# A change to a kernel

A Trainium2 kernel in raw Bass. Each change is traced through the code before it is run; then its result is given, and at the end why.

## The inputs

The reference program's inputs, by name, type and shape:

~~~text
x: float32 [2, 1024, 256]
ctx_1024: float32 [2, 154, 256]
fside_Bx16xSxS2_0: float32 [2, 16, 1024, 154]
mask_Bx16xSxS2_bk1: bool [2, 16, 1024, 154]
L0_attn_W_to: float32 [128, 256]
L0_attn_log_decay: float32 [64]
L0_attn_frequencies: float32 [64]
L0_attn_W_from: float32 [256, 128]
L0_attn_ln1_g: float32 [256]
L0_attn_ln1_b: float32 [256]
L0_attn_ln3_g: float32 [256]
L0_attn_ln3_b: float32 [256]
L0_attn_W_ffn1: float32 [1024, 256]
L0_attn_b_ffn1: float32 [1024]
L0_attn_W_ffn2: float32 [256, 1024]
L0_attn_b_ffn2: float32 [256]
L0_xattn_Wq: float32 [256, 256]
L0_xattn_bq: float32 [256]
L0_xattn_Wk: float32 [256, 256]
L0_xattn_bk: float32 [256]
L0_xattn_Wv: float32 [256, 256]
L0_xattn_bv: float32 [256]
L0_xattn_Wo: float32 [256, 256]
L0_xattn_bo: float32 [256]
L0_ffn_w1: float32 [1024, 256]
L0_ffn_conv_w: float32 [1024, 1, 3]
L0_ffn_conv_b: float32 [1024]
L0_ffn_w2: float32 [256, 1024]
L1_attn_Q: float32 [64, 256, 16]
L1_attn_K: float32 [64, 256, 16]
L1_attn_V: float32 [64, 256, 16]
L1_attn_W: float32 [256, 64, 16]
L1_xattn_q_weights: float32 [256, 16, 64]
L1_xattn_k_weights: float32 [256, 16, 64]
L1_xattn_v_weights: float32 [256, 16, 64]
L1_xattn_g_weights: float32 [256, 16, 64]
L1_xattn_g_bias: float32 [16, 64]
L1_xattn_o_weights: float32 [16, 64, 256]
L1_xattn_o_bias: float32 [256]
L1_ffn_w_gate: float32 [768, 256]
L1_ffn_w_up: float32 [768, 256]
L1_ffn_w_down: float32 [256, 768]
~~~

## The kernel

This version passes the check below. Parts that the changes do not touch are left out, as marked.

~~~python
from contextlib import ExitStack
import numpy as np
import concourse.bass as bass
from concourse import mybir
F32 = mybir.dt.float32
F32R = mybir.dt.float32r
BF16 = mybir.dt.bfloat16
U8 = mybir.dt.uint8
ALU = mybir.AluOpType
ACT = mybir.ActivationFunctionType
AX = mybir.AxisListType
P = 128
B, S, D = 2, 1024, 256
N = B * S
NT = N // P
BT = S // P
# ... lines 17 to 35 left out
class Stage:
    def __init__(self, prog, name, n=1, fence=True):
        self.prog, self.name, self.n, self.fence = prog, name, n, fence
        self.queue = {e: [] for e in ENGINES}
        self.signals = dict.fromkeys(ENGINES, 0)
        prog.stages.append(self)
        self.debug = {}
    def step(self, eng, fn, *waits, mark=None):
        self.queue[eng].append((waits, fn, None, mark))
        self.signals[eng] += 1
        return Token(self, eng, self.signals[eng])
    def join(self):
        for e in ENGINES:
            self.queue[e].append((dict(self.signals), None, None, "join"))
    def group(self, name):
        return Group(self.prog.sem(name), self)
    def dma(self, eng, group, fn, *waits):
        group.count += 1
        self.queue[eng].append((waits, fn, group, None))
    def pe(self, fn, *w):
        return self.step("pe", fn, *w)
    def act(self, fn, *w):
        return self.step("act", fn, *w)
    def dve(self, fn, *w, mark=None):
# ... lines 60 to 70 stand in the diff
            second[k]()
            k += 1
        if later:
            later.pop(0)()
class Program:
    def __init__(self, nc, ctx):
        self.nc, self.ctx, self.stages, self.names = nc, ctx, [], 0
        self.progress = {e: self.sem("progress_" + e) for e in ENGINES}
        self.alone = {e: self.sem("alone_" + e) for e in ENGINES}
    def sem(self, name):
        self.names += 1
        return self.ctx.enter_context(self.nc.semaphore(f"{name}_{self.names}"))
    def emit(self):
        base = dict.fromkeys(ENGINES, CREDIT)
        for s in self.stages:
# ... lines 86 to 88 left out
            s.end = dict(base)
# ... lines 90 to 93 left out
    def run(self, name, eng):
        eng.sem_inc(self.progress[name], CREDIT)
        before = None
        for s in self.stages:
            if before is not None:
                for other in ENGINES:
                    if before.end[other] > CREDIT:
                        eng.wait_ge(self.progress[other], before.end[other])
            before = s
# ... lines 103 to 109 left out
    def body(self, name, eng, s, i):
        waited = {}
        held = False
# ... lines 113 to 119 left out
        for waits, fn, group, mark in s.queue[name]:
# ... lines 121 to 129 left out
            for w in waits:
                if w is None:
                    continue
                if isinstance(w, Arrival):
                    eng.wait_ge(w.sem, 16 * w.count(i))
                    held = held or s.n > 1
                    continue
                if isinstance(w, Group):
                    here = w.stage is s
                    value = 16 * w.count * ((i + 1) if here else w.stage.n)
                    if waited.get(id(w)):
                        continue
                    waited[id(w)] = True
                    held = held or here
                    eng.wait_ge(w.sem, value)
                    continue
                here = w.stage is s
                key = (w.eng, w.lag, here)
                at = w.idx if here else w.stage.base[w.eng] + (w.stage.n - 1) * w.stage.signals[w.eng] + w.idx
                if waited.get(key, -1) >= at:
                    continue
                waited[key] = at
                if here:
                    assert w.lag <= 0 or s.base[w.eng] > s.signals[w.eng] * w.lag
                    at = s.base[w.eng] + (i - w.lag) * s.signals[w.eng] + w.idx
                    held = True
                eng.wait_ge(self.progress[w.eng], at)
                if name == "sp" and here and s.n > 1:
                    eng.sem_inc(self.alone[name], 1)
            if held and s.n > 1 and (name in ("pool", "sp") or mark == "alone"):
                eng.sem_inc(self.alone[name], 1)
            held = False
            last = fn(eng, i)
            s.debug[name] = last
            if group is None:
# ... lines 165 to 167 left out
def build(nc, a, out):
    ctx = ExitStack()
    with ctx:
        ctx.enter_context(nc.allow_non_contiguous_dma(reason="small vectors, read as columns"))
        pr = Program(nc, ctx)
# ... lines 173 to 176 left out
        def cols(t, start, n):
            return t[:, bass.ds(start, n)]
        PS = ctx.enter_context(nc.psum_tensor("PS", [P, 8, 512], F32))
        X = sb("X", [P, NT * D])
# ... lines 181 to 186 left out
        xs = sb("xs", [P, D])
        st6 = sb("st6", [P, 6])
        mv = sb("mv", [P, 2])
        rstd = sb("rstd", [P, 2])
        s0 = Stage(pr, "constants")
        g_x = s0.group("load_x")
        s0.dma("sp", g_x, lambda e, i: e.dma_start(X[:, :].rearrange("p (t d) -> p t d", d=D),
# ... lines 194 to 200 left out
        s0.dve(lambda e, i: e.tensor_copy(r[:, :], X[:, 0:D]), g_x)
        def flip(st, src, dst, waits=(), banks=(6, 7), split=4):
# ... lines 203 to 206 left out
            for n, k in enumerate(range(0, len(src), split)):
# ... lines 208 to 211 left out
                def tr(e, i, part=part, ps=ps, width=width):
# ... lines 213 to 215 left out
                t = st.pe(tr, *waits, read.get(bank))
                d = dst[n]
                cp = (lambda e, i, d=d, ps=ps, m=len(part), w=width: e.copy(d, ps[0:w, 0:m * P])) if n % 2 else \
                     (lambda e, i, d=d, ps=ps, m=len(part), w=width: e.tensor_copy(d, ps[0:w, 0:m * P]))
                read[bank] = st.act(cp, t) if n % 2 else st.dve(cp, t)
                last = (last or []) + [read[bank]]
            return last
        def stats(st, src, t):
            t = st.dve(lambda e, i: e.bn_stats(st6[:, :], src), t)
# ... lines 225 to 242 stand in the diff
            scale, turn, held = norm_steps(st, t, tile)
            scale()
            turn()
            return held["end"]
        sc = ExitStack()
        with sc:
            W1T = sb("W1T", [P, DC, 4 * D], scope=sc)
            W2T = sb("W2T", [P, 8, D], scope=sc)
# ... lines 251 to 259 left out
            with lo:
# ... lines 261 to 264 left out
                st = Stage(pr, "spectral weights")
# ... lines 266 to 288 left out
                t = st.dve(lambda e, i: e.tensor_scalar(par[:, 14:15], par[:, 13:14], float(np.pi / 2), None, ALU.add), t)
# ... lines 290 to 298 left out
            def affine_flip(st, t, tile, g, dst):
                t = stats(st, r[:, :], t)
                t = st.dve(lambda e, i: e.tensor_scalar(xs[:, :], r[:, :], mv[:, 0:1], rstd[:, 1:2], ALU.subtract, ALU.mult), t)
                def tr(e, i):
                    for c in range(DC):
                        m = e.transpose(PS[:, 7, c * P:(c + 1) * P], xs[:, c * P:(c + 1) * P], ident[:, :])
                    return m
                t = st.pe(tr, t)
                for c in range(DC):
                    st.act(lambda e, i, c=c: e.activation(dst[:, c, bass.ds(tile(i) * P, P)], PS[:, 7, c * P:(c + 1) * P], ACT.Identity,
                                                          scale=lnc[:, g + c:g + c + 1], bias=lnc[:, g + 2 + c:g + 3 + c]), t)
            st = Stage(pr, "first norm", NT)
            t = st.dve(lambda e, i: e.tensor_copy(r[:, :], cols(X, i * D, D)))
            affine_flip(st, t, lambda i: i, 0, XT)
            st = Stage(pr, "spectral input")
            for k in range(2):
# ... lines 315 to 323 left out
                ti = st.act(lambda e, i, k=k, sl=sl: e.mul(vr[:, sl], PS[:, 2 + k, :], par[:, 10:11]), t)
                tr_ = st.act(lambda e, i, k=k, sl=sl: e.mul(vi[:, sl], PS[:, k, :], par[:, 11:12]), t)
                st.dve(lambda e, i, k=k, sl=sl: e.scalar_tensor_tensor(vr[:, sl], PS[:, k, :], par[:, 9:10], vr[:, sl], ALU.mult, ALU.add), tr_)
                st.dve(lambda e, i, k=k, sl=sl: e.scalar_tensor_tensor(vi[:, sl], PS[:, 2 + k, :], par[:, 9:10], vi[:, sl], ALU.mult, ALU.add), tr_)
# ... lines 328 to 331 left out
            st = Stage(pr, "recurrence setup")
            t = st.pool(lambda e, i: e.memset(sq[:, :, :], 0.0))
            first = sq[:, 0, :].rearrange("p (t k) -> p t k", k=6)
            second = sq[:, 1, :].rearrange("p (t k) -> p t k", k=6)
            for dst, col in ((first[:, :, 0], 8), (first[:, :, 3], 8), (second[:, :, 0], 12), (second[:, :, 3], 7)):
                t = st.dve(lambda e, i, dst=dst, col=col: e.tensor_scalar(dst, dst, par[:, col:col + 1], None, ALU.add), t)
            st = Stage(pr, "recurrence", S // C)
            t = None
            for v, slot in ((vr, 2), (vi, 5)):
                t = st.dve(lambda e, i, v=v, slot=slot: e.tensor_copy(second[:, 0:C, slot], cols(v, i * C, C)))
            for k in range(C):
                d0 = bass.AP(sq, 6 * k + 5, [[2 * W, P], [-1, 6]])
                d1 = bass.AP(sq, W + 6 * k, [[2 * W, P], [1, 6]])
                t = st.dve(lambda e, i, d0=d0, d1=d1: e.tensor_tensor_scan(nx[:, :], d0, d1, 0.0, ALU.mult, ALU.add), t)
                o = bass.AP(sq, 6 * k + 7, [[2 * W, P], [W, 2], [3, 2]])
                t = st.dve(lambda e, i, o=o: e.tensor_scalar(o, bass.AP(nx, 2, [[6, P], [0, 2], [3, 2]]), 10.0, -10.0, ALU.min, ALU.max), t)
            st.dve(lambda e, i: e.tensor_copy(cols(vr, i * C, C), second[:, 1:C + 1, 1]), t, mark="alone")
            st.dve(lambda e, i: e.tensor_copy(cols(vi, i * C, C), second[:, 1:C + 1, 4]), t)
            st.dve(lambda e, i: e.tensor_copy(sq[:, :, 1:5:3], sq[:, :, 6 * C + 1:6 * C + 5:3]), t)
            zs = sb("zs", [P, P], scope=sc)
            for b in range(B):
                st = Stage(pr, "from spectrum", BT)
# ... lines 354 to 356 left out
                t = st.dve(lambda e, i, b=b: e.scalar_tensor_tensor(r[:, :], PS[:, 0, 0:D], 0.1, cols(X, (i + b * BT) * D, D), ALU.mult, ALU.add), t)
                st.pool(lambda e, i, b=b: e.tensor_tensor(cols(X, (i + b * BT) * D, D), cols(X, (i + b * BT) * D, D), r[:, :], ALU.add), t)
                affine_flip(st, t, lambda i, b=b: i + b * BT, 4, XT)
            hT = sb("hT", [P, 8, 512], scope=sc)
            b2s = sb("b2s", [P, D], scope=sc)
            st = Stage(pr, "bias")
            st.dve(lambda e, i: e.tensor_scalar(b2s[:, :], b2r[:, :], 0.1, None, ALU.mult))
            st = Stage(pr, "gelu network", N // 512)
            free, made = [None] * 3, []
            for k in range(8):
# ... lines 367 to 370 left out
                t = st.pe(mm, free[k % 3])
                free[k % 3] = st.act(lambda e, i, k=k: e.activation(hT[:, k, :], PS[:, k % 3, :], ACT.Gelu, bias=b1c[:, k:k + 1]), t)
            made = free[7 % 3]
            t = None
            for q in range(4):
# ... lines 376 to 380 left out
                tx = st.pool(lambda e, i, q=q: e.tensor_tensor(cols(X, (i * 4 + q) * D, D), cols(X, (i * 4 + q) * D, D), b2s[:, :], ALU.add), t)
                t = st.dve(lambda e, i, q=q: e.scalar_tensor_tensor(r[:, :], PS[:, 4, 0:D], 0.1, cols(X, (i * 4 + q) * D, D), ALU.mult, ALU.add), t, tx)
                t = norm(st, t, lambda i, q=q: i * 4 + q)
        KT = S2 - P
        ctxT = sb("ctxT", [P, DC, B * S2])
        with ExitStack() as lo:
            cm = sb("cm", [P, B, D], scope=lo)
            ct = sb("ct", [P, B, D], scope=lo)
            st = Stage(pr, "context")
# ... lines 390 to 403 left out
        def cross(name, dv, WQ, WK, WV, WO, load, qcol, kcol, vrow, orow, gate=None, bias=None, mask=None, qscale=1.0):
            hp = P // dv
            M = H // hp
            with ExitStack() as sc:
# ... lines 408 to 414 left out
                sS = sb(name + "S", [P, H, S2], scope=sc)
# ... lines 416 to 420 left out
                PT = sb(name + "PT", [P, 20, P], scope=sc)
                yT = sb(name + "yT", [P, M, P], scope=sc)
                if gate:
                    gT = sb(name + "gT", [P, M, P], scope=sc)
                if bias is not None:
                    bs = sb(name + "bs", [P, H, S2], scope=sc)
                    mk = sb(name + "mk", [P, H, S2], U8, scope=sc)
                st = Stage(pr, name + " setup")
                st.pool(lambda e, i: e.memset(Pt[:, :, :], 0.0))
                st.dve(lambda e, i: e.tensor_reduce(hm[:, :], ident[:, :].rearrange("p (h k) -> p h k", h=hp), AX.X, ALU.add))
                def batch(b):
                    st = Stage(pr, name + " keys")
# ... lines 433 to 435 left out
                    for m in range(M):
# ... lines 437 to 441 left out
                        if kcol is None:
# ... lines 443 to 448 left out
                    for k in range(0, E, 512):
# ... lines 450 to 461 left out
                        for j in range(hp):
                            n = nh // hp
                            dst = Vm[:, h0 + j:h0 + nh:hp, j * dv:(j + 1) * dv]
                            src = PS[:, bank, 0:w].rearrange("p (m j v) -> p m j v", j=hp, v=dv)[:, :, j, :]
                            if vrow is None:
                                st.dve(lambda e, i, dst=dst, src=src: e.tensor_copy(dst, src), t, zv)
                            else:
                                vb = vrow[:, 0:w].rearrange("p (m j v) -> p m j v", j=hp, v=dv)[:, :, j, :]
                                st.dve(lambda e, i, dst=dst, src=src, vb=vb: e.tensor_tensor(dst, src, vb, ALU.add), t, zv)
                        for h in range(h0, h0 + nh):
                            blk = h // 4 if dv == 16 else h // hp
                            j = h % 4
                            dst = Vt[32 * j:32 * j + KT, blk, (h % hp) * dv:(h % hp + 1) * dv]
                            src = PS[0:KT, bank + 1, (h - h0) * dv:(h - h0 + 1) * dv]
                            if vrow is None:
                                st.act(lambda e, i, dst=dst, src=src: e.copy(dst, src), t, zt)
                            else:
                                vb = vrow[0:KT, h * dv:(h + 1) * dv]
                                st.dve(lambda e, i, dst=dst, src=src, vb=vb: e.tensor_tensor(dst, src, vb, ALU.add), t, zt)
                    arrived = {}
                    def fetch(st, tile, group, *waits):
                        st.dma("sp", group, lambda e, i: e.dma_start(bs[:, :, :], bias[b, :, bass.ds(tile(i) * P, P), :].rearrange("h q k -> q h k")), *waits)
                        st.dma("sp", group, lambda e, i: e.dma_start(mk[:, :, :], mask[b, :, bass.ds(tile(i) * P, P), :].rearrange("h q k -> q h k")), *waits)
                    halves = range((M + 3) // 4)
                    def project(st, tile, W, dst, hf, bank, evac, *waits):
                        ms = list(range(hf * 4, min(M, hf * 4 + 4)))
                        def mm(e, i):
                            for q, m in enumerate(ms):
                                for c in range(DC):
# ... lines 491 to 503 stand in the diff
                            tq[hf] = project(st, tile, WQ, qT, hf, 0, ev, tq.get(hf - 1))
                        pieces = [(m, j, min(3, hp - j)) for m in range(M) for j in range(0, hp, 3)]
                        def scores(n, m, j, w):
                            bank = 1 + n % 3
                            h0 = m * hp + j
                            src = PS[:, bank, 0:w * S2]
                            own = sS[:, h0:h0 + w, :]
                            t = st.pe(lambda e, i: e.matmul(src, qT[:, m, :], Kbd[:, m, j * S2:(j + w) * S2], start=True, stop=True), tq[m // 4], free[n % 3])
                            if bias is not None:
                                bb = bs[:, h0:h0 + w, :].rearrange("p h k -> p (h k)")
                                t = free[n % 3] = last["bias"] = st.dve(lambda e, i: e.tensor_tensor(own.rearrange("p h k -> p (h k)"), src, bb, ALU.add), t, ready)
                                src3 = own
                            else:
                                src3 = src.rearrange("p (h k) -> p h k", h=w)
                            t = st.dve(lambda e, i: e.tensor_reduce(nm[:, h0:h0 + w], src3, AX.X, ALU.max, negate=True), t)
                            for h in range(w):
                                te = st.act(lambda e, i, h=h: e.activation(sS[:, h0 + h, :], src3[:, h, :], ACT.Exp, bias=nm[:, h0 + h:h0 + h + 1], accum_out=sm[:, h0 + h:h0 + h + 1]), t)
                            if bias is None:
# ... lines 522 to 527 stand in the diff
                            if mask is not None:
                                t = last["mask"] = st.dve(lambda e, i: e.tensor_tensor(sS[:, h0:h1, :], sS[:, h0:h1, :], mk[:, h0:h1, :], ALU.mult), t, ready)
                            rb = lambda w: bass.AP(rl, h0, [[H, P], [1, 8], [0, w]])
                            st.pool(lambda e, i: e.tensor_tensor(Pm[:, h0:h1, :], sS[:, h0:h1, 0:P], rb(P), ALU.mult), t, tr_, flipped)
                            st.pool(lambda e, i: e.tensor_tensor(Pt[:, h0:h1, 0:KT], sS[:, h0:h1, P:S2], rb(KT), ALU.mult), t, tr_, flipped)
                        steps = []
                        for n, (m, j, w) in enumerate(pieces):
                            if j == 0 and m % 4 == 0:
                                steps.append(lambda m=m: queries(m // 4))
                            steps.append(lambda n=n, m=m, j=j, w=w: scores(n, m, j, w))
                            if m * hp + j + w in (8, H):
                                steps.append(lambda h0=m * hp + j + w - 8: normalise(h0))
# ... lines 540 to 547 stand in the diff
                        def turn(n):
                            bank = 4 + n % 2
                            srcs = [Pm[:, 4 * n + q, :] if n < 4 else Pt[:, 4 * q:4 * q + 4, :].rearrange("p h k -> p (h k)") for q in range(4)]
                            def tr(e, i):
                                for q, x in enumerate(srcs):
                                    y = e.transpose(PS[:, bank, q * P:(q + 1) * P], x, ident[:, :])
                                return y
                            t = st.pe(tr, free.get(bank))
                            if n == 4:
                                carry["flipped"] = t
                            dst = PT[:, 4 * n:4 * n + 4, :].rearrange("p n q -> p (n q)")
                            if n % 2:
                                free[bank] = st.act(lambda e, i: e.copy(dst, PS[:, bank, :]), t)
                            else:
                                free[bank] = st.dve(lambda e, i: e.tensor_copy(dst, PS[:, bank, :]), t)
                            pts.append(free[bank])
                        def values(hf):
                            bank = 4 + hf
                            def pv(e, i):
                                for q, m in enumerate(range(hf * 4, min(M, hf * 4 + 4))):
                                    o = PS[:, bank, q * P:(q + 1) * P]
                                    for j in range(hp):
                                        e.matmul(o, Vm[:, m * hp + j, :], PT[:, m * hp + j, :], start=j == 0, stop=False)
                                    if dv == 16:
                                        for t4 in (2 * m, 2 * m + 1):
                                            x = e.matmul(o, Vt[:, t4, :], PT[:, 16 + t4, :], start=False, stop=t4 == 2 * m + 1)
                                    else:
                                        x = e.matmul(o, Vt[:, m, :], PT[:, 16 + m // 2, :], start=False, stop=True)
                                return x
                            t = st.pe(pv, *pts)
                            ms = slice(hf * 4, min(M, hf * 4 + 4))
                            w = (ms.stop - ms.start) * P
                            dst = yT[:, ms, :].rearrange("p m q -> p (m q)")
                            if gate:
                                ty.append(st.dve(lambda e, i: e.tensor_tensor(dst, PS[:, bank, 0:w], gT[:, ms, :].rearrange("p m q -> p (m q)"), ALU.mult), t, tg[hf]))
                            else:
                                ty.append(st.dve(lambda e, i: e.tensor_copy(dst, PS[:, bank, 0:w]), t))
                        def out_():
                            T = lambda i: tile(i) + b * BT
                            tx = st.pool(lambda e, i: e.tensor_tensor(cols(X, T(i) * D, D), cols(X, T(i) * D, D), orow[:, :], ALU.add))
                            def oproj(e, i):
# ... lines 589 to 601 stand in the diff
                        fetch(st, lambda i: 0, gb)
                        more = lambda st, tile: lambda *t: fetch(st, tile, gb, *t)
                        at = lambda count: Arrival(gb, count)
# ... lines 605 to 619 stand in the diff
            wT = {k: sb("x0" + k + "T", [P, DC, D], scope=sc) for k in ("Wq", "Wk", "Wv", "Wo")}
            raw = {k: sb("x0" + k, [P, DC, D], scope=sc) for k in ("Wq", "Wk", "Wv", "Wo")}
            colv = sb("x0col", [P, 6], scope=sc)
            bvr = sb("x0bv", [P, D], scope=sc)
            bor = sb("x0bo", [P, D], scope=sc)
            st = Stage(pr, "cross attention 0 weights")
            g = st.group("load_cross0")
            for k in raw:
# ... lines 628 to 636 left out
            cross("x0", 16, lambda c, m: wT["Wq"][:, c, m * P:(m + 1) * P], lambda c, m: wT["Wk"][:, c, m * P:(m + 1) * P],
                  lambda c, k, w: wT["Wv"][:, c, :], lambda m: wT["Wo"][:, m, :], None, colv[:, 4:6], colv[:, 2:4], bvr, bor, qscale=0.25)
# ... lines 639 to 641 left out
        def ternary_network(sc):
# ... lines 643 to 647 left out
            with ExitStack() as lo:
# ... lines 649 to 651 left out
                st = Stage(pr, "ternary weights")
# ... lines 653 to 659 left out
                for n in range(2):
# ... lines 661 to 664 left out
                    t = st.dve(lambda e, i, n=n: e.tensor_scalar(wj[:, :], wr[n][:, :], wsc[:, 4 + n:5 + n], MAGIC, ALU.mult, ALU.add), t)
                    t = st.dve(lambda e, i, n=n: e.tensor_scalar(wj[:, :], wj[:, :], MAGIC + 1, MAGIC - 1, ALU.min, ALU.max), t)
                    prev = t = st.dve(lambda e, i, n=n: e.tensor_scalar(wi[n][:, :], wj[:, :], MAGIC, None, ALU.subtract), t)
# ... lines 668 to 691 left out
            def first_product(b):
                st = Stage(pr, "ternary first product", BT)
                T = lambda i, b=b: i + b * BT
                t = st.dve(lambda e, i: e.tensor_reduce(am[:, :], cols(X, T(i) * D, D), AX.X, ALU.max, apply_absolute_value=True))
                ts, td = row_scale(st, t, s4, am[:, :], wsc[:, 2:3], 0, None)
                t = st.dve(lambda e, i: e.tensor_scalar(r[:, :], cols(X, T(i) * D, D), s4[:, 2:3], MAGIC, ALU.mult, ALU.add), ts)
                t = st.dve(lambda e, i: e.tensor_scalar(xi[:, :], r[:, :], MAGIC, None, ALU.subtract), t)
                def tr(e, i):
# ... lines 700 to 702 left out
                tt = st.pe(tr, t)
# ... lines 704 to 706 left out
                for hf in range(2):
                    def mm(e, i, hf=hf):
                        for q in range(4):
                            k = hf * 4 + q
                            for c in range(DC):
                                m = e.matmul(PS[:, hf, q * P:(q + 1) * P], w1i[:, c, k * P:(k + 1) * P], xiT[:, c, :], start=c == 0, stop=c == DC - 1)
                        return m
                    t = st.pe(mm, ti)
                    st.dve(lambda e, i, hf=hf, b=b: e.tensor_tensor(hb[:, hf * 4:hf * 4 + 4, b, bass.ds(1 + i * P, P)], PS[:, hf, :].rearrange("p (k q) -> p k q", q=P),
# ... lines 716 to 722 left out
            def second_product(b):
                st = Stage(pr, "convolution", S // 512)
                free = [None, None]
                for k in range(EC):
                    y = cv[:, k % 2, :]
                    t = st.act(lambda e, i, k=k, y=y, b=b: e.activation(y, hb[:, k, b, bass.ds(1 + i * 512, 512)], ACT.Identity, scale=cw[:, k, 1:2], bias=cw[:, k, 3:4]), free[k % 2])
                    t = st.dve(lambda e, i, k=k, y=y, b=b: e.scalar_tensor_tensor(y, hb[:, k, b, bass.ds(i * 512, 512)], cw[:, k, 0:1], y, ALU.mult, ALU.add), t)
                    t = st.dve(lambda e, i, k=k, y=y, b=b: e.scalar_tensor_tensor(y, hb[:, k, b, bass.ds(2 + i * 512, 512)], cw[:, k, 2:3], y, ALU.mult, ALU.add), t)
                    ts = free[k % 2] = st.act(lambda e, i, k=k, y=y: e.activation(hs[:, k, :], y, ACT.Silu), t)
                t = ts
                tprev = None
                def tile(q, t, tprev):
                    qs = slice(q * P, (q + 1) * P)
                    def tr(e, i, qs=qs):
                        for k in range(EC):
                            m = e.transpose(PS[:, k // 4, (k % 4) * P:(k % 4 + 1) * P], hs[:, k, qs], ident[:, :])
                        return m
                    t = st.pe(tr, t, tprev)
                    t = st.dve(lambda e, i: e.tensor_reduce(am[:, :], PS[:, 0:2, :], AX.XY, ALU.max, apply_absolute_value=True), t)
                    ts, td = row_scale(st, t, s5[:, q, :], am[:, :], wsc[:, 3:4], 0, None)
                    t = spread(st, ts, s5[:, q, 2:3], 5)
                    t = st.act(lambda e, i: e.copy(rsb[:, :], PS[:, 5, 0:P]), t)
                    t = st.dve(lambda e, i, qs=qs: e.tensor_tensor(hm_[:, :, :], hs[:, :, qs], bass.AP(rsb, 0, [[P, P], [0, EC], [1, P]]), ALU.mult), t)
                    t = st.dve(lambda e, i: e.tensor_scalar(hq[:, :, :], hm_[:, :, :], MAGIC, MAGIC, ALU.add, ALU.subtract), t)
                    def mm(e, i):
                        for k in range(EC):
                            m = e.matmul(PS[:, 4, 0:D], hq[:, k, :], w2i[:, k, :], start=k == 0, stop=k == EC - 1)
                        return m
                    t = st.pe(mm, t)
                    T = lambda i, b=b, q=q: i * 4 + q + b * BT
                    t = st.dve(lambda e, i, q=q, T=T: e.scalar_tensor_tensor(r[:, :], PS[:, 4, 0:D], s5[:, q, 3:4], cols(X, T(i) * D, D), ALU.mult, ALU.add), t)
                    return norm(st, t, T)
# ... lines 755 to 761 left out
        def causal_attention(sc):
            YT = sb("YT", [P, HP, S], scope=sc)
            WzT = sb("WzT", [P, HP, D], scope=sc)
            ys = sb("ys", [P, HP, P], scope=sc)
            def output(b):
                st = Stage(pr, "causal output", BT)
                T = lambda i: i + b * BT
# ... lines 769 to 774 left out
                t = st.dve(lambda e, i: e.scalar_tensor_tensor(r[:, :], PS[:, 0, 0:D], 1.0 / 16, cols(X, T(i) * D, D), ALU.mult, ALU.add), t)
                norm(st, t, T)
            with ExitStack() as inner:
                wqkv = [sb(f"w{k}T", [P, DC, H * 64], scope=inner) for k in "qkv"]
                with ExitStack() as lo:
# ... lines 780 to 782 left out
                    st = Stage(pr, "causal weights")
# ... lines 784 to 788 left out
                    def prep(k, c, hf, bank):
                        v = raw[k][:, :].rearrange("q (d h) -> q h d", h=H)
                        def tr(e, i):
                            for q in range(8):
                                m = e.transpose(PS[:, bank, q * 64:(q + 1) * 64], v[:, hf * 8 + q, c * P:(c + 1) * P], ident[0:64, 0:64])
                            return m
                        t = st.pe(tr, g, used.get(bank))
                        dst = wqkv[k][:, c, hf * 512:(hf + 1) * 512]
                        used[bank] = (st.act(lambda e, i: e.copy(dst, PS[:, bank, :]), t) if bank % 2 else
                                      st.dve(lambda e, i: e.tensor_copy(dst, PS[:, bank, :]), t))
                    for n, (k, c, hf) in enumerate((k, c, hf) for k in range(3) for c in range(DC) for hf in range(2)):
                        prep(k, c, hf, n % 4)
# ... lines 801 to 806 left out
                for s in range(2):
                    sets.append({
# ... lines 809 to 813 left out
                        "V": sb(f"V{s}", [P, BT, P], scope=inner),
                    })
                vT = sb("vT", [P, S], scope=inner)
                nmx = sb("nmx", [P, 2, BT, 2], scope=inner)
                nm16 = sb("nm16", [P, 2, BT], scope=inner)
# ... lines 819 to 823 left out
                st = Stage(pr, "causal setup")
# ... lines 825 to 832 left out
                def prepare(st, b, pair, u, carry):
                    free = {6: carry.get(6), 7: carry.get(7)}
                    read = carry.get("read" + u["name"])
                    turn = [0]
# ... lines 837 to 839 left out
                    def bank_():
                        turn[0] += 1
                        return 6 + turn[0] % 2
                    def weights():
                        for k in range(3):
                            tw.append(st.act(lambda e, i, k=k: e.copy(wp[:, k, :, :], wqkv[k][:, :, bass.ds(pair(i) * P, P)]), carry.get("projected")))
                    def project(k, blk):
# ... lines 847 to 852 left out
                        t = carry["projected"] = st.pe(mm, tw[k], free[bank])
                        if k == 2:
                            free[bank] = done["v", blk] = st.act(lambda e, i: e.copy(vT[:, sl], PS[:, bank, :]), t, carry.get("turned"))
                            return
                        for h in range(2):
                            src = PS[h * 64:h * 64 + 64, bank, :]
                            if k == 0:
                                for half in range(2):
                                    th = st.act(lambda e, i, h=h, half=half, src=src: e.copy(u["qhi"][half * 64:half * 64 + 64, h, sl], src), t, read)
                                free[bank] = done["q", blk] = st.dve(lambda e, i, h=h, src=src: e.tensor_tensor(
                                    u["q2"][0:64, h, sl], src, u["qhi"][h * 64:h * 64 + 64, h, sl].bitcast(F32), ALU.subtract), th, read)
                            else:
                                th = st.act(lambda e, i, h=h, src=src: e.copy(u["khl"][0:64, h, sl], src), t, read)
                                th = st.act(lambda e, i, h=h, src=src: e.copy(u["k2"][0:64, h, sl], src), t, read)
                                free[bank] = done["k", blk] = st.dve(lambda e, i, h=h, src=src: e.tensor_tensor(
                                    u["khl"][64:P, h, sl], src, u["khl"][0:64, h, sl].bitcast(F32), ALU.subtract), th, read)
                    def values_(hf):
                        bank = bank_()
                        def tr(e, i):
                            for q in range(4):
                                m = e.transpose(PS[:, bank, q * P:(q + 1) * P], vT[:, (hf * 4 + q) * P:(hf * 4 + q + 1) * P], ident[:, :])
                            return m
                        t = carry["turned"] = st.pe(tr, done["v", hf], free[bank])
                        free[bank] = carry["values"] = st.act(lambda e, i: e.copy(u["V"][:, hf * 4:hf * 4 + 4, :].rearrange("p j v -> p (j v)"), PS[:, bank, :]), t, read)
                    def maximum(h, qt, part):
# ... lines 878 to 885 left out
                        t = st.pe(mm, done["q", qt // 4], done["k", part], free[bank])
                        done["m", h] = free[bank] = st.dve(lambda e, i: e.tensor_reduce(nmx[:, h, qt, part:part + 1], PS[:, bank, 0:k1 - k0], AX.X, ALU.max, negate=True), t, carry.get(("nmx", h)))
                    def maxima(h):
                        bank = bank_()
                        t = carry["nmx", h] = st.dve(lambda e, i: e.tensor_reduce(nm16[:, h, :], nmx[:, h, :, :], AX.X, ALU.min), done["m", h], carry.get(("nm16", h)))
                        t = carry["nm16", h] = st.pe(lambda e, i: e.transpose(PS[0:BT, bank, 0:P], nm16[:, h, :], ident[:, :]), t, free[bank])
                        free[bank] = carry["maxima"] = st.dve(lambda e, i: e.tensor_tensor(
                            u["q2"][64:64 + BT, h, :].rearrange("p (t q) -> p t q", q=P),
                            bass.AP(PS, bank * 512, [[8 * 512, BT], [0, BT], [1, P]]), bass.AP(ident, 0, [[P, BT], [1, BT], [0, P]]), ALU.mult), t, read)
                        carry[6], carry[7] = free[6], free[7]
                    out_ = [lambda: (weights(), project(0, 0))]
                    out_ += [lambda k=k, blk=blk: project(k, blk) for k, blk in ((1, 0), (2, 0), (0, 1), (1, 1), (2, 1))]
                    out_ += [lambda hf=hf: values_(hf) for hf in range(2)]
                    for h in range(2):
                        out_ += [lambda h=h, qt=qt, part=part: maximum(h, qt, part) for qt in range(BT) for part in range(1 + (qt >= 4))]
                        out_.append(lambda h=h: maxima(h))
                    return out_
                def attend(st, b, pair, u, carry):
                    free = carry.setdefault("free", [None] * 4)
                    used = carry.setdefault("used", [[] for _ in range(6)])
                    ready = [carry.get("maxima"), carry.get("values")]
                    summed = carry.setdefault("summed", {})
                    held = {}
                    sums = {}
                    def scores(qb, j, n):
                        c0 = max(0, (j - 4 * qb) * P)
                        q0, q1 = qb * 512 + c0, (qb + 1) * 512
                        for h in range(2):
# ... lines 914 to 923 left out
                            t = st.pe(mm, free[bank], *ready)
                            t = free[bank] = held[h] = st.act(lambda e, i, bank=bank, slot=slot: e.activation(px[:, slot, o], PS[:, bank, o], ACT.Exp, scale=1.0 / 256), t, *used[slot])
                            dst, src = sp_[:, qb, h, o], px[:, slot, o]
                            used[slot] = []
                        return [held[0], held[1]]
                    def add(qb, j, n, ts):
                        c0 = max(0, (j - 4 * qb) * P)
                        for h in range(2):
                            adder = (st.pool, st.dve)[h]
                            slot, before = 2 * (n % 3) + h, 2 * ((n - 1) % 3) + h
                            dst, src, one = sp_[:, qb, h, c0:512], px[:, slot, c0:512], px[:, before, c0:512]
                            if j == 0 and qb == 0:
                                sums[h] = adder(lambda e, i, h=h, slot=slot: e.tensor_copy(sp_[:, 0, h, 0:P], px[:, slot, 0:P]), ts[h], summed.get(0))
                                used[slot].append(sums[h])
                            elif j == 1:
                                sums[h] = adder(lambda e, i, dst=dst, src=src, one=one: e.tensor_tensor(dst, one, src, ALU.add), ts[h], summed.get(qb))
# ... lines 940 to 944 left out
                    def values(qb, j, n, ts, first):
                        c0 = max(0, (j - 4 * qb) * P)
                        def mm(e, i):
                            for h in range(2):
                                m = e.matmul(PS[h * 64:(h + 1) * 64, 4, c0:512], u["V"][:, j, h * 64:(h + 1) * 64], px[:, 2 * (n % 3) + h, c0:512],
                                             start=j == 0, stop=j == 4 * qb + 3, skip_group_check=True)
                            return m
                        t = st.pe(mm, *ts, first)
                        for h in range(2):
                            used[2 * (n % 3) + h].append(t)
                        return t
                    state = {"n": carry.get("n", 0), "y": carry.get("y")}
                    waiting = []
                    def turn(qb, j):
                        ts = scores(qb, j, state["n"])
                        if waiting:
                            add(*waiting[-1])
                        waiting.append((qb, j, state["n"], ts))
                        if len(waiting) > 2:
                            values(*waiting.pop(0), state["y"])
                        state["n"] += 1
                    def close(qb):
                        add(*waiting[-1])
                        while waiting:
                            ty = values(*waiting.pop(0), state["y"])
# ... lines 970 to 974 left out
                        dst = lambda i: YT[:, bass.ds(pair(i), 1), qb * 512:(qb + 1) * 512].rearrange("p o q -> p (o q)")
# ... lines 976 to 989 left out
                    out_ = []
# ... lines 991 to 1012 left out
        def cross_attention_1(sc):
# ... lines 1014 to 1025 left out
            cross("x1", 64, lambda c, m: w["q"][:, c, m * P:(m + 1) * P], lambda c, m: w["k"][:, c, m * P:(m + 1) * P],
                  lambda c, k, n: w["v"][:, c, k:k + n], lambda m: wo[:, m, :], None, None, None, None, bor,
                  gate=(lambda c, m: w["g"][:, c, m * P:(m + 1) * P], gcol),
# ... lines 1029 to 1033 left out
        def swiglu_network(sc):
            wT = {k: sb(f"f{k}T", [P, DC, IC * P], scope=sc) for k in ("gate", "up")}
# ... lines 1036 to 1089 left out
            free = [None] * 4
# ... lines 1091 to 1172 left out
~~~

## The check

Each version is built for the chip and then run in the instruction-level simulator with its race detector on. The run must end, and the outputs must be finite and agree with the reference within bounds. A version can fail by a data race, a semaphore race, a deadlock, NaN or inf, wrong values, a read of memory that it has not written, or a refusal by the build. The simulator fills memory that was never written with NaN and refuses most reads of bytes that still belong to an earlier tile.

## Change 1, to the kernel above

~~~diff
--- before.py
+++ after.py
@@ -60,11 +60,11 @@
         return self.step("dve", fn, *w, mark=mark)
     def pool(self, fn, *w):
         return self.step("pool", fn, *w)
-def weave(first, second, spare=0, later=()):
+def weave(first, second, lead=0, spare=0, later=()):
     n, m = len(first), len(second)
     i = k = 0
     while i < n or k < m:
-        if k >= m or (i < n and i * m <= k * (n - spare)):
+        if k >= m or (i < n and (i - lead) * m <= k * (n - spare - lead)):
             first[i]()
             i += 1
         else:
@@ -225,18 +225,18 @@
             t = st.dve(lambda e, i: e.bn_aggr(mv[:, :], st6[:, :]), t, mark="alone")
             t = st.pool(lambda e, i: e.tensor_scalar(rstd[:, 0:1], mv[:, 1:2], 1e-5, None, ALU.add), t)
             return st.pool(lambda e, i: e.tensor_tensor(rstd[:, 1:2], rstd[:, 0:1], neghalf[:, :], ALU.pow), t)
-        def norm_steps(st, t, tile):
+        def norm_steps(st, t, tile, turned=lambda: None):
             held = {}
             def scale():
                 s = stats(st, r[:, :], t() if callable(t) else t)
-                held["t"] = s = st.dve(lambda e, i: e.tensor_scalar(xs[:, :], r[:, :], mv[:, 0:1], rstd[:, 1:2], ALU.subtract, ALU.mult), s)
+                held["t"] = s = st.dve(lambda e, i: e.tensor_scalar(xs[:, :], r[:, :], mv[:, 0:1], rstd[:, 1:2], ALU.subtract, ALU.mult), s, turned())
                 st.pool(lambda e, i: e.tensor_copy(cols(X, tile(i) * D, D), xs[:, :]), s)
             def turn():
                 def tr(e, i):
                     for c in range(DC):
                         m = e.transpose(PS[:, 7, c * P:(c + 1) * P], xs[:, c * P:(c + 1) * P], ident[:, :])
                     return m
-                s = st.pe(tr, held["t"])
+                s = held["turned"] = st.pe(tr, held["t"])
                 held["end"] = st.act(lambda e, i: e.copy(XT[:, :, bass.ds(tile(i) * P, P)], PS[:, 7, 0:D].rearrange("p (c q) -> p c q", c=DC)), s)
             return scale, turn, held
         def norm(st, t, tile):
@@ -491,13 +491,15 @@
                                     x = e.matmul(PS[:, bank, q * P:(q + 1) * P], W(c, m), XT[:, c, bass.ds((tile(i) + b * BT) * P, P)], start=c == 0, stop=c == DC - 1)
                             return x
                         t = st.pe(mm, *waits)
+                        if evac is None:
+                            return st.act(lambda e, i: e.mul(dst[:, ms[0]:ms[-1] + 1, :].rearrange("p m q -> p (m q)"), PS[:, bank, 0:len(ms) * P], qscale), t)
                         for q, m in enumerate(ms):
                             r_ = st.act(lambda e, i, q=q, m=m: evac(e, dst[:, m, :], PS[:, bank, q * P:(q + 1) * P], m), t)
                         return r_
                     def probabilities(st, tile, carry, ready=None, after=None):
                         tq, free, last = {}, [None] * 3, {}
                         if qcol is None:
-                            ev = lambda e, d, s, m: e.mul(d, s, qscale)
+                            ev = None
                         else:
                             ev = lambda e, d, s, m: e.activation(d, s, ACT.Identity, scale=qscale, bias=qcol[:, m:m + 1])
                         def queries(hf):
@@ -522,6 +524,8 @@
                                 free[n % 3] = te
                             last["exp"] = te
                         def normalise(h0):
+                            while carry["turns"]:
+                                carry["turns"].pop(0)()
                             h1 = h0 + 8
                             t, flipped = last["exp"], carry["flipped"]
                             tr_ = st.dve(lambda e, i: e.reciprocal(rl[:, h0:h1], sm[:, h0:h1]), t)
@@ -540,8 +544,8 @@
                         if after:
                             steps.append(lambda: after(last["bias"], last["mask"]))
                         return steps
-                    def result(st, tile, carry):
-                        free, pts, tg, ty, left = {}, [], {}, [], {}
+                    def result(st, tile, carry, before=None):
+                        free, pts, tg, ty = {}, [], {}, []
                         def gates(hf):
                             WG, gcol = gate
                             tg[hf] = project(st, tile, WG, gT, hf, 6, lambda e, d, s, m: e.activation(d, s, ACT.Sigmoid, bias=gcol[:, m:m + 1]), tg.get(hf - 1))
@@ -589,13 +593,28 @@
                                 for m in range(M):
                                     x = e.matmul(PS[:, 7, D:2 * D], yT[:, m, :], WO(m), start=m == 0, stop=m == M - 1)
                                 return x
-                            t = st.pe(oproj, *ty)
-                            left["t"] = st.dve(lambda e, i: e.tensor_tensor(r[:, :], PS[:, 7, D:2 * D], cols(X, T(i) * D, D), ALU.add), t, tx)
-                        scale, flipx, _ = norm_steps(st, lambda: left["t"], lambda i: tile(i) + b * BT)
-                        nothing = lambda: None
-                        return [lambda n=n: turn(n) for n in range(5)] + ([lambda hf=hf: gates(hf) for hf in halves] if gate else []) + \
-                            [lambda hf=hf: values(hf) for hf in halves] + \
-                            [out_, scale, nothing, nothing, flipx]
+                            t = st.pe(oproj, *ty, carry.get("copied"))
+                            carry["r"] = st.dve(lambda e, i: e.tensor_tensor(r[:, :], PS[:, 7, D:2 * D], cols(X, T(i) * D, D), ALU.add), t, tx, carry.get("scaled"))
+                        carry["turns"] = [lambda n=n: turn(n) for n in range(5)]
+                        def next_turn():
+                            if carry["turns"]:
+                                carry["turns"].pop(0)()
+                        steps = [next_turn] * 5 + ([lambda hf=hf: gates(hf) for hf in halves] if gate else []) + \
+                            [lambda hf=hf: values(hf) for hf in halves] + [out_]
+                        if before:
+                            scale, flipx = settle(st, before, carry)
+                            steps.insert(1, scale)
+                            steps.insert(5, flipx)
+                        return steps
+                    def settle(st, tile, carry):
+                        scale, flipx, held = norm_steps(st, lambda: carry.get("r"), lambda i: tile(i) + b * BT, lambda: carry.get("turned"))
+                        def first():
+                            scale()
+                            carry["scaled"] = held["t"]
+                        def second():
+                            flipx()
+                            carry["turned"], carry["copied"] = held["turned"], held["end"]
+                        return first, second
                     st = Stage(pr, name + " first tile")
                     if bias is not None:
                         gb = st.group(name + "_bias_and_mask")
@@ -605,15 +624,20 @@
                     else:
                         more = lambda st, tile: None
                         at = lambda count: None
-                    weave(probabilities(st, lambda i: 0, {"flipped": None}, at(lambda i: 2), more(st, lambda i: 1)), [])
-                    st = Stage(pr, name + " attention", BT - 2)
+                    weave(probabilities(st, lambda i: 0, {"flipped": None, "turns": []}, at(lambda i: 2), more(st, lambda i: 1)), [])
+                    st = Stage(pr, name + " second tile")
                     carry = {}
-                    weave(result(st, lambda i: i, carry), probabilities(st, lambda i: i + 1, carry, at(lambda i: 2 * i + 4), more(st, lambda i: i + 2)))
+                    weave(result(st, lambda i: 0, carry), probabilities(st, lambda i: 1, carry, at(lambda i: 4), more(st, lambda i: 2)), lead=2)
+                    st = Stage(pr, name + " attention", BT - 3)
+                    carry = {}
+                    weave(result(st, lambda i: i + 1, carry, lambda i: i), probabilities(st, lambda i: i + 2, carry, at(lambda i: 2 * i + 6), more(st, lambda i: i + 3)), lead=2, spare=0)
                     st = Stage(pr, name + " last tiles")
                     carry = {}
-                    weave(result(st, lambda i: BT - 2, carry), probabilities(st, lambda i: BT - 1, carry, at(lambda i: 2 * BT)))
+                    weave(result(st, lambda i: BT - 2, carry, lambda i: BT - 3), probabilities(st, lambda i: BT - 1, carry, at(lambda i: 2 * BT)), lead=2)
                     st = Stage(pr, name + " last tile")
-                    weave(result(st, lambda i: BT - 1, {}), [])
+                    carry = {}
+                    for step in result(st, lambda i: BT - 1, carry, lambda i: BT - 2) + list(settle(st, lambda i: BT - 1, carry)):
+                        step()
                 for b in range(B):
                     batch(b)
         def cross_attention_0(sc):
~~~

### Trace

1. The diff, hunk by hunk.
 - `weave`: gains `lead`, which shifts the interleaving ratio. Order only.
 - `norm_steps`: gains `turned`, an added wait on the DVE write of `xs`, and `held["turned"]`, the PE token. Buffers `xs`, bank 7.
 - `project`: with `evac is None`, one ACT `mul` over up to 512 columns of bank 0 into `qT`; `ev = None` when `qcol is None`.
 - `normalise`: first empties `carry["turns"]`.
 - `result`: gains `before`; loses its own trailing scale and flip.
 - Tail of `result`, and `settle`: `out_` waits on `copied` and `scaled`; `turns` becomes a list; `settle` normalises the previous tile. Buffers `r`, `xs`, `X`, `XT`, bank 7.
 - Stages: first tile, second tile, attention (BT-3), last tiles, last tile; new `Arrival` counts.

2. `weave`. With `lead=0` the formula is the old one, so keyword callers keep their order. A caller passing `spare` by position would shift, but those calls are left out. With `lead=2` and i = 0, 1, 2 the left side is at most 0, so three steps of `first` run before any of `second`. For i = 3 it needs m <= k(n-2). Both lists are exhausted, and with m = 0 `k >= m` takes `first`. Each list keeps its own order.

3. `project`. For x1, dv = 64 gives hp = 2, M = 8, so ms is 0..3 or 4..7: destination [P, 512], source `PS[:, 0, 0:512]`, exactly one bank. ScalarE may read PSUM and write SBUF. One token replaces the last of four; `tq[m // 4]` makes every reader wait for it, and hf = 1 gets `tq.get(0)` before rewriting bank 0. Could the write hit `qT` while the previous tile's scores read it? The ACT write waits for a projection that follows those matmuls on PE, and the Trainium skill's TensorE page says MATMULs start and complete in program order. Closed. Gates pass a lambda, so they never take the new branch.

4. Tile coverage, BT = 8. First tile: probabilities 0. Second: result 0, probabilities 1. Attention, i = 0..4: settle 0..4, result 1..5, probabilities 2..6. Last tiles: settle 5, result 6, probabilities 7. Last tile: settle 6, result 7, settle 7. Every tile is settled once, after its result.

5. DMA counts for x1. Two DMAs before the first tile make 2. The first tile fetches tile 1 (4), the second fetches tile 2 (6), and loop trip i fetches i+3. Waits: 2, 4, then 2i+6 = 6, 10, 14 at i = 0, 2, 4, then 16. At i = 0 six have been issued; after i = 4, 6 + 10 = 16, equal to `2 * BT`. Fetches end at tile 7. Each later fetch waits on `last["bias"], last["mask"]`, which follow the full-count arrival wait, so no partial count from two fetches can meet a wait.

6. `carry`. Python evaluates `result(...)` first, setting `carry["turns"]`; the first tile passes `"turns": []`. Can `normalise` read `carry["flipped"]` before it exists? Its `while` pops every remaining turn, and turn 4 sets `flipped`, before `t, flipped = ...`. So the pool writes of `Pm` and `Pt` wait for the last transpose reading the old ones. Later `next_turn` steps become empty. Five `next_turn` steps precede `values`, so `pts` holds five tokens before `pv`, and banks 4 and 5 have been evacuated when `pv` writes them.

7. Step positions with `before` and no gate: turn, scale, turn, turn, turn, flip, turn, values, out. With gates the first six are the same. So `scaled` and `copied` are set before `out_` uses them.

8. `r` across trips. In the loop `carry.get("r")` is None when `scale` is traced, so `bn_stats` carries no token for the `r` written by the previous trip's `out_`. Is this a DVE read-after-write without a wait? The VectorE page says the drain does not make that safe. Lines 113-119, where an iteration fence would stand, are left out. The printed code does need one: `turn(0)` transposes `Pm`, written by pool in the previous trip, with only `free.get(4)` = None as its wait. To order `r`, such a fence on PE also has to cover DVE's writes. In the new order, `turn(0)` on PE comes first, its DVE copy waits for that transpose, and `bn_stats` follows that copy in the strict-FIFO DVE queue. So a PE fence over all engines orders `r` even if DVE is not fenced against itself. Between stages `run` waits for `before.end[other]` of every engine, DVE included, which covers second tile to attention, attention to last tiles, and on to the last tile.

9. `r` overwrite. `out_` writes `r` waiting on `scaled`, the DVE write of `xs`, the last reader of the old `r`; in the last tile the second `scale` waits on the real `carry["r"]`. Ordered.

10. `xs`. In the last tile the second `scale` rewrites it. The PE reader is covered by `turned()`, read lazily after the first `flipx` set it. The pool copy into `X` also reads `xs`: the new write waits for the pool `pow`, a later pool count of one progress semaphore, so the copy has finished. In the loop, the earlier flip and copy belong to the previous trip and fall under the fence. `mv`, `st6` and `rstd`: pool rewrites `rstd` after a wait on the new `bn_aggr`, which follows the old DVE reader. Closed.

11. Bank 7. `flipx` writes columns 0:256 on PE, ACT copies them, `oproj` writes 256:512, DVE reads them. `oproj` waits on `copied`, so no PE write meets the ACT read. `flipx` waits on `held["t"]`, a DVE op behind the previous `out_` read. In the final settle it comes after `carry["r"]`. The PSUM page's bank × quadrant rule is kept. In the second tile `copied` is None, but no flip is in that stage.

12. `X` and `XT`. `scale` writes `X` tile i, whose reader finished in the previous trip; `tx` and `out_` touch tile i+1. `flipx` writes `XT` tile i, gates read i+1, queries i+2. The delayed write of tile i has no reader before the next phase, and the stage wait covers that.

13. Build and deadlock. No tensors are added. Every token is created before its use, so the queues have no backward wait. None waits are skipped. `settle` is defined in `batch` before any call to `result`.

14. Weighing. No fault followed from the printed lines. The riskiest access is the untokened `bn_stats` read of `r` in the loop; `turn(0)` ahead of `scale`, with the fence that `Pm` already needs and the stage waits in `run`, closes it. The forecast is a pass, with residual doubt over the unseen fence lines.

Verdict before the run: it passes the check (chance of passing: 84 in 100).

### Result

The version passed the check.

## Why change 1 passed

A near version failed with a data race:

~~~text
PsumBankConflict: PSUM bank conflict (core 0): PE WRITE(PS) and the earlier Activation READ(PS) both use PSUM bank 7, partitions 0-31, and nothing orders them: the earlier instruction is Activation instruction #300 and engine PE is only synchronized with Activation instructions through #299.
Prior Instruction I-5836 : ACT TensorCopy wait:S[progress_pe_1]>=499 out=[dt.float32@XT_set+640:[[4096, 128], [2048, 2], [1, 128]]] in=[dt.float32@PS_set+3584:[[4096, 128], [1, 256]]]  update:S[progress_act_2]++1
[cut]
~~~

From that version to this one:

~~~diff
--- before.py
+++ after.py
@@ -594,5 +594,5 @@
                                     x = e.matmul(PS[:, 7, D:2 * D], yT[:, m, :], WO(m), start=m == 0, stop=m == M - 1)
                                 return x
-                            t = st.pe(oproj, *ty)
+                            t = st.pe(oproj, *ty, carry.get("copied"))
                             carry["r"] = st.dve(lambda e, i: e.tensor_tensor(r[:, :], PS[:, 7, D:2 * D], cols(X, T(i) * D, D), ALU.add), t, tx, carry.get("scaled"))
                         carry["turns"] = [lambda n=n: turn(n) for n in range(5)]
@@ -614,5 +614,5 @@
                         def second():
                             flipx()
-                            carry["turned"] = held["turned"]
+                            carry["turned"], carry["copied"] = held["turned"], held["end"]
                         return first, second
                     st = Stage(pr, name + " first tile")
@@ -631,5 +631,5 @@
                     st = Stage(pr, name + " attention", BT - 3)
                     carry = {}
-                    weave(result(st, lambda i: i + 1, carry, lambda i: i), probabilities(st, lambda i: i + 2, carry, at(lambda i: 2 * i + 6), more(st, lambda i: i + 3)), lead=2, spare=2)
+                    weave(result(st, lambda i: i + 1, carry, lambda i: i), probabilities(st, lambda i: i + 2, carry, at(lambda i: 2 * i + 6), more(st, lambda i: i + 3)), lead=2, spare=0)
                     st = Stage(pr, name + " last tiles")
                     carry = {}
~~~

The place that could most easily break is PSUM bank 7. `flipx` transposes the previous tile into columns 0:256, ACT copies them to `XT`, and `oproj` writes `PS[:, 7, D:2 * D]` in the same bank. Before the change the flip came after `out_` in its step list; now it comes before `out_` in the same stage, so PE writes the bank soon after ACT reads it. The columns are disjoint, but the bank and quadrants are the same, and the skill's PSUM page forbids two engines there at once.

What keeps it right is `carry["copied"] = held["end"]` in `second()`, the ACT copy's token, and `st.pe(oproj, *ty, carry.get("copied"))`. The flip is inserted at position 5 and `out_` stands last, so the token exists when `out_` is traced.

The near version lacked both. Its message names the pair: ACT instruction #300 reads `PS_set+3584` (7 × 512, bank 7) into `XT_set`, 256 columns, which is the flip's copy, and PE was synchronized only through #299, one instruction short. The message does not name the PE write. Offset 640 is tile 5 of 128 columns, which among the stages that differ or share the changed lines only `last tiles` flips (`BT - 3`), and the one PE write to bank 7 traced after that flip in the stage is `oproj`. The differing lines supply that wait. The `spare=2` to `spare=0` edit also differs; its effect alone was not run.

On a chip. No chip run of this version is shown, and a pass in the simulator leaves that open.

The trace in hindsight. Step 11 decided it: "`oproj` waits on `copied`, so no PE write meets the ACT read" is the line whose absence failed in the near version. Step 14 instead called the `bn_stats` read of `r` the riskiest access; the near version's run points to bank 7.

Recounted: BT = 8 gives loop trips 0 to 4, arrival waits 2, 4, 6 to 14 and 16, and 6 + 10 = 16 DMAs.

Step 8 rested on the left-out fence lines and argued from what `Pm` needs; the pass settles that doubt for the simulator only.

To carry over. When a step that uses one half of a PSUM bank is moved ahead of a PE write to the other half, check that the PE write waits on the other engine's evacuation of that bank, disjoint columns notwithstanding.
